# Reordered setup: weight loads split over two queues, per-use load semaphores, fewer setup buffers, and a different placing of the weighted sums in the last pair-producing slot

A Trainium2 kernel in raw Bass, reviewed for correctness before it was run.

## The reference

~~~python
import numpy as np
import jax
import jax.numpy as jnp
def _softmax(x, axis=-1):
    return jax.nn.softmax(x, axis=axis)
def _gelu(x):
    return jax.nn.gelu(x, approximate=True)
def _silu(x):
    return jax.nn.silu(x)
def _sigmoid(x):
    return jax.nn.sigmoid(x)
def _layernorm(x, axis=-1, eps=1e-05):
    m = jnp.mean(x, axis=axis, keepdims=True)
    v = jnp.var(x, axis=axis, keepdims=True)
    return (x - m) / jnp.sqrt(v + eps)
def _scatter_add(tgt, idx, src, axis=0):
    return tgt.at[idx].add(src)
def _segment_sum(src, seg, n):
    return jax.ops.segment_sum(src, seg, n)
kernel_name = 'mk_adj_resnorm_d2_adj_r2_151f9c'
def setup_inputs(seed: int=0):
    np.random.seed(seed)
    _w = jnp.asarray
    def _rec_inputs():
        import jax
        import jax.numpy as jnp
        _gk = jax.random.key(seed)
        x = -0.003407 + 1.001 * jax.random.normal(jax.random.fold_in(_gk, 1), (64, 128, 128), jnp.float32)
        _a = jax.random.bernoulli(jax.random.fold_in(_gk, 2), 0.125, (64, 128, 128))
        _a = jnp.logical_or(_a, jnp.swapaxes(_a, -1, -2))
        _a = jnp.logical_or(_a, jnp.eye(128, dtype=bool))
        _af = _a.astype(jnp.float32)
        _af = _af * jax.random.uniform(jax.random.fold_in(_gk, 3), (64, 128, 128), jnp.float32, 0.05, 1)
        adj = _af
        return (x, adj)
    x, adj = _rec_inputs()
    def _L0_gnn_setup():
        import jax, jax.numpy as jnp
        import numpy as np
        B, S, H, HID = (1, 512, 128, 128)
        LN_EPS = 1e-05
        def _layernorm(y, gamma, beta):
            mu = jnp.mean(y, axis=-1, keepdims=True)
            var = jnp.mean(jnp.square(y - mu), axis=-1, keepdims=True)
            return (y - mu) * jax.lax.rsqrt(var + LN_EPS) * gamma + beta
        key = jax.random.key(seed)
        ks = jax.random.split(key, 8)
        x = jax.random.normal(ks[0], (B, S, H), dtype=jnp.float32)
        adj = jax.random.uniform(ks[1], (B, S, S), dtype=jnp.float32)
        W1 = jax.random.normal(ks[2], (2 * H, HID), dtype=jnp.float32) / np.sqrt(2 * H)
        b1 = jnp.zeros((HID,), dtype=jnp.float32)
        W2 = jax.random.normal(ks[3], (HID, HID), dtype=jnp.float32) / np.sqrt(HID)
        b2 = jnp.zeros((HID,), dtype=jnp.float32)
        gamma = jnp.ones((HID,), dtype=jnp.float32)
        beta = jnp.zeros((HID,), dtype=jnp.float32)
        return {'x': x, 'adj': adj, 'W1': W1, 'b1': b1, 'W2': W2, 'b2': b2, 'gamma': gamma, 'beta': beta}
    _L0_gnn_all = _L0_gnn_setup()
    _L0_gnn_in = {k: v for k, v in _L0_gnn_all.items() if k in ('W1', 'b1', 'W2', 'b2', 'gamma', 'beta')}
    del _L0_gnn_all
    def _L1_gnn_setup():
        import jax, jax.numpy as jnp
        import numpy as np
        C = 128
        key = jax.random.key(seed)
        k_h, k_A, k_Ww, k_Wb, k_aw, k_ab = jax.random.split(key, 6)
        B, N = (8, 1024)
        h = jax.random.normal(k_h, (B, N, C), dtype=jnp.float32)
        A = jax.random.uniform(k_A, (B, N, N), dtype=jnp.float32)
        lim_W = 1.0 / np.sqrt(C)
        W_w = jax.random.uniform(k_Ww, (C, C), minval=-lim_W, maxval=lim_W, dtype=jnp.float32)
        W_b = jax.random.uniform(k_Wb, (C,), minval=-lim_W, maxval=lim_W, dtype=jnp.float32)
        lim_a = 1.0 / np.sqrt(2 * C)
        a_w = jax.random.uniform(k_aw, (2 * C,), minval=-lim_a, maxval=lim_a, dtype=jnp.float32)
        a_b = jax.random.uniform(k_ab, (), minval=-lim_a, maxval=lim_a, dtype=jnp.float32)
        return {'h': h, 'A': A, 'W_w': W_w, 'W_b': W_b, 'a_w': a_w, 'a_b': a_b}
    _L1_gnn_all = _L1_gnn_setup()
    _L1_gnn_in = {k: v for k, v in _L1_gnn_all.items() if k in ('W_w', 'W_b', 'a_w', 'a_b')}
    del _L1_gnn_all
    return {'x': x, 'adj': adj, 'L0_gnn_W1': _L0_gnn_in['W1'], 'L0_gnn_b1': _L0_gnn_in['b1'], 'L0_gnn_W2': _L0_gnn_in['W2'], 'L0_gnn_b2': _L0_gnn_in['b2'], 'L0_gnn_gamma': _L0_gnn_in['gamma'], 'L0_gnn_beta': _L0_gnn_in['beta'], 'L1_gnn_W_w': _L1_gnn_in['W_w'], 'L1_gnn_W_b': _L1_gnn_in['W_b'], 'L1_gnn_a_w': _L1_gnn_in['a_w'], 'L1_gnn_a_b': _L1_gnn_in['a_b']}
def reference(x, adj, L0_gnn_W1, L0_gnn_b1, L0_gnn_W2, L0_gnn_b2, L0_gnn_gamma, L0_gnn_beta, L1_gnn_W_w, L1_gnn_W_b, L1_gnn_a_w, L1_gnn_a_b):
    import jax
    import jax.numpy as jnp
    def _L0_gnn_ref(x, adj, W1, b1, W2, b2, gamma, beta):
        import jax, jax.numpy as jnp
        import numpy as np
        B, S, H, HID = (1, 512, 128, 128)
        LN_EPS = 1e-05
        def _layernorm(y, gamma, beta):
            mu = jnp.mean(y, axis=-1, keepdims=True)
            var = jnp.mean(jnp.square(y - mu), axis=-1, keepdims=True)
            return (y - mu) * jax.lax.rsqrt(var + LN_EPS) * gamma + beta
        hi = jnp.einsum('bsh,hk->bsk', x, W1[:H])
        hj = jnp.einsum('bsh,hk->bsk', x, W1[H:])
        h = jax.nn.relu(hi[:, :, None, :] + hj[:, None, :, :] + b1)
        y = jnp.einsum('bijk,kl->bijl', h, W2) + b2
        y = _layernorm(y, gamma, beta)
        out = jnp.einsum('bij,bijh->bih', adj, y)
        return out
    def _L1_gnn_ref(h, A, W_w, W_b, a_w, a_b):
        import jax, jax.numpy as jnp
        import numpy as np
        C = 128
        Wh = jnp.einsum('bnc,dc->bnd', h, W_w) + W_b
        si = Wh @ a_w[:C]
        sj = Wh @ a_w[C:]
        s = si[:, :, None] + sj[:, None, :] + a_b
        e = jnp.exp(s) * A
        alpha = e / jnp.sum(e, axis=2, keepdims=True)
        h_prime = jnp.einsum('bij,bjc->bic', alpha, h)
        return h_prime
    x = _layernorm(x + _L0_gnn_ref(x, adj, L0_gnn_W1, L0_gnn_b1, L0_gnn_W2, L0_gnn_b2, L0_gnn_gamma, L0_gnn_beta), axis=-1)
    x = _layernorm(x + _L1_gnn_ref(x, adj, L1_gnn_W_w, L1_gnn_W_b, L1_gnn_a_w, L1_gnn_a_b), axis=-1)
    return x
_drawn_inputs = setup_inputs
def setup_inputs(seed=0):
    import zlib
    import numpy as np
    out = dict(_drawn_inputs(seed))
    spreads = {'L0_gnn_b1': (0.0, 0.1),
     'L0_gnn_b2': (0.0, 0.1),
     'L0_gnn_gamma': (1.0, 0.2),
     'L0_gnn_beta': (0.0, 0.1)}
    factors = {'L1_gnn_W_w': 3.976, 'L1_gnn_W_b': 8.0, 'L1_gnn_a_w': 3.81}
    for name, (base, spread) in spreads.items():
        noise = np.random.default_rng([zlib.crc32(name.encode()), seed]).standard_normal(out[name].shape)
        drawn = base * np.exp(spread * noise) if base else spread * noise
        out[name] = jnp.asarray(drawn.astype(out[name].dtype))
    for name, factor in factors.items():
        out[name] = (out[name] * factor).astype(out[name].dtype)
    return out
~~~

## The kernel before

This version passed the check below.

~~~python
from contextlib import ExitStack
from math import sqrt
import concourse.bass as bass
from concourse import mybir
def gnn_pair_kernel(nc, x, adj, W1, b1, W2, b2, gamma, beta, Ww, Wb, aw, ab, out):
    F32 = mybir.dt.float32
    ALU = mybir.AluOpType
    ACT = mybir.ActivationFunctionType
    B, S, H = x.shape
    K = W2.shape[0]
    EPS = 1e-5
    UNIT = 8
    UNITS = S // UNIT
    QUART = 4
    QUARTS = S // QUART
    QPU = UNIT // QUART
    HRING = 4
    YRING = 5
    GROUPS, GROUP = 4, 32
    LAST = S - 1
    CHUNK = 4
    CHUNKS = GROUP // CHUNK
    POOL_WEIGHTS_UNIT, POOL_RESIDUAL_UNIT = 5, 6
    SUM_AT = {u: c for c, u in enumerate((4, 6, 7, 9, 10, 12, 13, 15))}
    ctx = ExitStack()
    with ctx:
        def sb(name, shape):
            return ctx.enter_context(nc.sbuf_tensor(name, shape, F32))
        def ps(name, shape):
            return ctx.enter_context(nc.psum_tensor(name, shape, F32))
        def sem(name):
            return ctx.enter_context(nc.semaphore(name))
        w1a, w1b = sb("w1a", [H, K]), sb("w1b", [H, K])
        w2, w2T = sb("w2", [K, K]), sb("w2T", [K, K])
        b1c, b2col, gcol = sb("b1c", [K, 1]), sb("b2col", [K, 1]), sb("gcol", [K, 1])
        beta_rows = sb("beta_rows", [S, K])
        ww, wbc = sb("ww", [K, K]), sb("wbc", [K, 1])
        a1c, a2c, abc = sb("a1c", [K, 1]), sb("a2c", [K, 1]), sb("abc", [S, 1])
        ident, ones = sb("ident", [S, S]), sb("ones", [S, S])
        house, centre = sb("house", [K, K]), sb("centre", [K, K])
        basis, basis_half = sb("basis", [K, K]), sb("basis_half", [K, K])
        b2c, b2c_rep = sb("b2c", [K, 1]), sb("b2c_rep", [K, S])
        gdiag = sb("gdiag", [K, K])
        a1rep, a2rep, wbrep, a12 = sb("a1rep", [K, S]), sb("a2rep", [K, S]), sb("wbrep", [K, S]), sb("a12", [K, 1])
        w_pair = sb("w_pair", [K, K])
        w_back = sb("w_back", [K, K])
        v1row, v2row = sb("v1row", [S, K]), sb("v2row", [S, K])
        score_c = sb("score_c", [S, 1])
        bnorm = sb("bnorm", [S, 1])
        epsc = sb("epsc", [S, 1])
        x_in, adj_in = sb("x_in", [S, 2, H]), sb("adj_in", [S, 2, S])
        x_res, adj_res = sb("x_res", [S, 2, H]), sb("adj_res", [S, 2, S])
        adj_sum, beta_part, x_beta = sb("adj_sum", [S, 1]), sb("beta_part", [S, H]), sb("x_beta", [S, H])
        s_ij, e_ij, s_terms = sb("s_ij", [S, 2]), sb("e_ij", [S, 2]), sb("s_terms", [S, 2, K])
        x1s = sb("x1s", [S, K + 1])
        vsum, vmean = sb("vsum", [S, 2]), sb("vmean", [S, 2])
        xT = sb("xT", [H, S])
        adjT, adjS = sb("adjT", [S, 2, S]), sb("adjS", [S, 2, S])
        aT, bT = sb("aT", [K, 2, S]), sb("bT", [K, 2, S])
        h = sb("h", [K, HRING, UNIT, S])
        y = sb("y", [S, 2, S, K])
        squares = ctx.enter_context(nc.sbuf_tensor("squares", [S, YRING, QUART, K], mybir.dt.bfloat16))
        q = sb("q", [S, 2, S])
        ln_v = sb("ln_v", [S, S])
        rstd = sb("rstd", [S, S])
        wz = sb("wz", [S, GROUPS, CHUNKS, GROUP])
        part = sb("part", [S, CHUNK])
        o_sb, oT_sb = sb("o_sb", [S, K]), sb("oT_sb", [K, S])
        x1e = sb("x1e", [S, K + 1])
        st1, mv1, ln1, rs1 = sb("st1", [S, 6]), sb("mv1", [S, 2]), sb("ln1", [S, 1]), sb("rs1", [S, 1])
        rz = sb("rz", [S, 1])
        st2, mv2, ln2, rs2 = sb("st2", [S, 6]), sb("mv2", [S, 2]), sb("ln2", [S, 1]), sb("rs2", [S, 1])
        x_out = sb("x_out", [S, K])
        y_ps = [ps(f"y_ps{n}", [S, QUART, K]) for n in range(YRING)]
        agg_ps = ps("agg_ps", [S, 512])
        prep_ps = tail_ps = ps("prep_ps", [S, 4, 128])
        att_ps = ps("att_ps", [S, 512])
        setup_ps = y_ps[YRING - 1]
        v = tail_ps[:, 2, :]
        x1p = att_ps[:, 2 * K:3 * K]
        z_e, z_r = att_ps[:, K + 1:K + 2], att_ps[:, K + 2:K + 3]
        x2p = att_ps[:, 3 * K:4 * K]
        s_w, s_w1 = sem("weights_loaded"), sem("first_layer_weights_loaded")
        s_const = sem("constants_built")
        s_setup_pe = sem("setup_products")
        s_setup_dve = sem("setup_vector_steps")
        s_ready = sem("setup_done")
        s_two, s_zero, s_part = sem("twos_preset"), sem("wz_zeroed"), sem("parts_marked")
        x_loaded, adj_loaded, xres_loaded, stored = (
            [sem(f"{n}_{p}") for p in range(2)] for n in ("x_loaded", "adj_loaded", "xres_loaded", "out_stored"))
        xT_sb_s, adjT_sb_s = sem("xT_in_sbuf"), sem("adjT_in_sbuf")
        ab_ps_s, ab_sb_s = sem("ab_in_psum"), sem("ab_in_sbuf")
        u_ready, h_ready = sem("preact_ready"), sem("h_ready")
        y_in_psum, y_stored, q_done = sem("y_in_psum"), sem("y_stored"), sem("q_done")
        v_ready, ln_v_ready, rstd_ready, w_ready, adjS_ready = sem("v_ready"), sem("ln_v_ready"), sem("rstd_ready"), sem("w_ready"), sem("adjS_ready")
        agg_done, o_part, o_stored, oT_ps_s, oT_sb_s, f_ps_s = sem("agg_done"), sem("o_part"), sem("o_stored"), sem("oT_in_psum"), sem("oT_in_sbuf"), sem("f_in_psum")
        x1p_ready, st1_ready, mv1_ready, ln1_ready, rs1_ready = sem("x1p_ready"), sem("st1_ready"), sem("mv1_ready"), sem("ln1_ready"), sem("rs1_ready")
        x1_ready, e_ready, x1s_ready, att_done = sem("x1_ready"), sem("exp_ready"), sem("x1s_ready"), sem("attention_in_psum")
        z_e_ready, z_r_ready = sem("row_sum_scaled"), sem("row_sum_inverted")
        rz_ready, x2p_ready, st2_ready, mv2_ready, ln2_ready, rs2_ready = sem("rz_ready"), sem("x2p_ready"), sem("st2_ready"), sem("mv2_ready"), sem("ln2_ready"), sem("rs2_ready")
        adj_sum_ready, beta_part_ready, x_beta_ready, sj_ready, si_ready = (
            sem(n) for n in ("adj_sum_ready", "beta_part_ready", "x_beta_ready", "sj_ready", "si_ready"))
        s_passed = sem("statistics_wait_passed")
        out_ready = sem("out_ready")
        def run_slots(engine, slot):
            for t in range(B + 2):
                slot(t, t // 2, t % 2, t < B, t + 1 < B, 1 <= t <= B, t >= 2, min(t, 4), t * QUARTS % YRING)
        def nth16(half, p, off):
            return (half + (p + off) // 2 + 1) * 16
        block = ctx.enter_context(nc.Block())
        @block.sync
        def _(sp):
            def load_blocks(dst, src, sem):
                for n in range(GROUPS):
                    rows = slice(n * GROUP, (n + 1) * GROUP)
                    sp.dma_start(dst[rows].rearrange("r (m c) -> r m c", c=GROUP),
                                 src[:, rows].rearrange("(m r) c -> r m c", r=GROUP)).then_inc(sem, 16)
            for b in range(2):
                load_blocks(x_in[:, b, :], x[b], x_loaded[b])
                load_blocks(adj_in[:, b, :], adj[b], adj_loaded[b])
                if b == 0:
                    sp.dma_start(w1a[:], W1[0:H, :]).then_inc(s_w1, 16)
                    sp.dma_start(w1b[:], W1[H:2 * H, :]).then_inc(s_w1, 16)
                    sp.dma_start(b1c[:], b1.rearrange("(p o) -> p o", o=1)).then_inc(s_w1, 16)
            def slot(t, half, p, pairs, prep, gather, tail, early, first_bank):
                if pairs and not (isinstance(t, int) and t + 2 >= B):
                    sp.wait_ge(xT_sb_s, t + 1)
                    load_blocks(x_in[:, p, :], x[bass.ds(t + 2, 1)].rearrange("o s h -> (o s) h"), x_loaded[p])
                    sp.wait_ge(adjT_sb_s, t + 1)
                    load_blocks(adj_in[:, p, :], adj[bass.ds(t + 2, 1)].rearrange("o s h -> (o s) h"), adj_loaded[p])
                if gather:
                    if early >= 3:
                        sp.wait_ge(x_beta_ready, t - 2)
                    sp.dma_start(x_res[:, 1 - p, :], x[bass.ds(t - 1, 1)].rearrange("o s h -> (o s) h")).then_inc(xres_loaded[1 - p], 16)
                    sp.dma_start(adj_res[:, 1 - p, :], adj[bass.ds(t - 1, 1)].rearrange("o s h -> (o s) h")).then_inc(xres_loaded[1 - p], 16)
                if tail:
                    sp.wait_ge(out_ready, t - 1)
                    sp.dma_start(out[bass.ds(t - 2, 1)].rearrange("o s h -> (o s) h"), x_out[:]).then_inc(stored[p], 16)
            run_slots(sp, slot)
            for p in range(2):
                sp.wait_ge(stored[p], 16 * (B // 2))
        @block.gpsimd
        def _(pool):
            nc.gpsimd.memset(ident[:], 0.0).then_inc(s_const, 1)
            nc.gpsimd.memset(house[:], -1.0 / (K - sqrt(K))).then_inc(s_const, 1)
            nc.gpsimd.memset(ones[:], 1.0).then_inc(s_const, 1)
            pool.wait_ge(s_const, 3)
            nc.gpsimd.affine_select(out=ident[:], in_=ident[:], compare_op=ALU.not_equal, fill=1.0, base=0,
                                    pattern=[[-1, S]], channel_multiplier=1).then_inc(s_const, 1)
            nc.gpsimd.affine_select(out=house[:], in_=house[:], compare_op=ALU.not_equal, fill=1.0 / sqrt(K),
                                    base=-(K - 1), pattern=[[0, K]], channel_multiplier=1).then_inc(s_const, 1)
            nc.gpsimd.memset(epsc[:], EPS).then_inc(s_const, 1)
            def pair_weights(t, p, early):
                pool.wait_ge(rstd_ready, t)
                pool.wait_ge(adjT_sb_s, t)
                if early >= 2:
                    pool.wait_ge(agg_done, (t - 1) * CHUNKS)
                else:
                    pool.wait_ge(s_zero, 1)
                if early >= 3:
                    pool.wait_ge(att_done, t - 2)
                flat = wz[:]
                columns = bass.AP(flat.tensor, flat.offset,
                                  [list(flat.ap[0]), [CHUNKS * GROUP, GROUPS], [GROUP + CHUNK, CHUNKS], [1, CHUNK]])
                nc.gpsimd.tensor_tensor(columns, adjT[:, 1 - p, :].rearrange("j (g c s) -> j g c s", g=GROUPS, s=CHUNK),
                                        rstd[:].rearrange("j (c s g) -> j g c s", g=GROUPS, s=CHUNK), ALU.mult).then_inc(w_ready, 1)
                nc.gpsimd.tensor_copy(adjS[:, 1 - p, :], adjT[:, 1 - p, :]).then_inc(adjS_ready, 1)
            def slot(t, half, p, pairs, prep, gather, tail, early, first_bank):
                for u in range(UNITS):
                    if gather and u == POOL_WEIGHTS_UNIT:
                        pair_weights(t, p, early)
                    if tail and u == POOL_RESIDUAL_UNIT:
                        pool.wait_ge(beta_part_ready, t - 1)
                        pool.wait_ge(xres_loaded[p], nth16(half, p, -2) * 2)
                        nc.gpsimd.tensor_tensor(x_beta[:], beta_part[:], x_res[:, p, :], ALU.add).then_inc(x_beta_ready, 1)
                    if not pairs:
                        continue
                    if early == 0 and u == HRING:
                        nc.gpsimd.memset(wz[:], 0.0).then_inc(s_zero, 1)
                    if u == 0:
                        pool.wait_ge(ab_sb_s, t + 1)
                    if not (early == 0 and u < HRING):
                        pool.wait_ge(y_in_psum, t * QUARTS + (u - HRING + 1) * QPU)
                    shape = [K, QPU, GROUPS, S]
                    a_now = aT[:, p, :].rearrange("k (g r) -> k r g", g=GROUPS)[:, u * QPU:(u + 1) * QPU, :]
                    nc.gpsimd.tensor_tensor(
                        h[:, u % HRING].rearrange("k (r g) s -> k r g s", g=GROUPS),
                        bT[:, p, :].unsqueeze(1).unsqueeze(1).broadcast_to(shape),
                        a_now.unsqueeze(3).broadcast_to(shape), ALU.add).then_inc(u_ready, 1)
            run_slots(pool, slot)
        @block.scalar
        def _(act):
            def copy(dst, src):
                return nc.scalar.activation(dst, src, ACT.Copy)
            def relu(t, u):
                act.wait_ge(u_ready, t * UNITS + u + 1)
                nc.scalar.activation(h[:, u % HRING], h[:, u % HRING], ACT.Relu).then_inc(h_ready, 1)
            col = lambda a: a.rearrange("(p o) -> p o", o=1)
            act.dma_start(b2col[:], col(b2)).then_inc(s_w, 16)
            act.dma_start(w2[:], W2[:, :]).then_inc(s_w, 16)
            act.dma_start(gcol[:], col(gamma)).then_inc(s_w, 16)
            act.dma_start(ww[:], Ww[:, :]).then_inc(s_w, 16)
            act.dma_start(wbc[:], col(Wb)).then_inc(s_w, 16)
            act.dma_start(a1c[:], col(aw[0:K])).then_inc(s_w, 16)
            act.dma_start(a2c[:], col(aw[K:2 * K])).then_inc(s_w, 16)
            act.dma_start(abc[:], ab.broadcast_to([S, 1])).then_inc(s_w, 16)
            act.dma_start(beta_rows[:], beta.rearrange("(o k) -> o k", o=1).broadcast_to([S, K])).then_inc(s_w, 16)
            nc.scalar.preload_act_table_set("natural_log_exp_and_others")
            for u in range(2):
                relu(0, u)
            def slot(t, half, p, pairs, prep, gather, tail, early, first_bank):
                for u in range(UNITS):
                    if pairs:
                        ahead = u + 2
                        if ahead < UNITS:
                            relu(t, ahead)
                        elif prep:
                            relu(t + 1, ahead - UNITS)
                    if gather and u == 1:
                        act.wait_ge(v_ready, t)
                        nc.scalar.activation(ln_v[:], v, ACT.Ln, bias=epsc[:, 0:1], scale=1.0 / K).then_inc(ln_v_ready, 1)
                        act.wait_ge(ln_v_ready, t)
                        if early >= 2:
                            act.wait_ge(w_ready, t - 1)
                        nc.scalar.activation(rstd[:], ln_v[:], ACT.Exp, scale=-0.5).then_inc(rstd_ready, 1)
                    if tail and u == 2:
                        act.wait_ge(adj_sum_ready, t - 1)
                        if early >= 3:
                            act.wait_ge(x_beta_ready, t - 2)
                        nc.scalar.activation(beta_part[:], beta_rows[:], ACT.Identity, scale=adj_sum[:, 0:1]).then_inc(beta_part_ready, 1)
                    if tail and u == 3:
                        act.wait_ge(oT_ps_s, t - 1)
                        if early >= 3:
                            act.wait_ge(f_ps_s, t - 2)
                        copy(oT_sb[:], tail_ps[:, 0, :]).then_inc(oT_sb_s, 1)
                    if tail and u == 7:
                        act.wait_ge(mv1_ready, t - 1)
                        nc.scalar.activation(ln1[:], mv1[:, 1:2], ACT.Ln, bias=epsc[:, 0:1]).then_inc(ln1_ready, 1)
                        act.wait_ge(ln1_ready, t - 1)
                        nc.scalar.activation(rs1[:], ln1[:], ACT.Exp, scale=-0.5).then_inc(rs1_ready, 1)
                    if tail and u == 9:
                        act.wait_ge(si_ready, t - 1)
                        act.wait_ge(sj_ready, t - 1)
                        if early >= 3:
                            act.wait_ge(rz_ready, t - 2)
                        nc.scalar.activation(e_ij[:], s_ij[:], ACT.Exp).then_inc(e_ready, 1)
                        act.wait_ge(e_ready, t - 1)
                        act.wait_ge(x1_ready, t - 1)
                        nc.scalar.activation(x1s[:], x1e[:], ACT.Identity, scale=e_ij[:, 1:2]).then_inc(x1s_ready, 1)
                    if tail and u == 14:
                        act.wait_ge(mv2_ready, t - 1)
                        nc.scalar.activation(ln2[:], mv2[:, 1:2], ACT.Ln, bias=epsc[:, 0:1]).then_inc(ln2_ready, 1)
                        act.wait_ge(ln2_ready, t - 1)
                        nc.scalar.activation(rs2[:], ln2[:], ACT.Exp, scale=-0.5).then_inc(rs2_ready, 1)
                    if pairs:
                        for k in range(u * QPU, (u + 1) * QPU):
                            if k == 0 and early >= 2:
                                act.wait_ge(agg_done, (t - 1) * CHUNKS)
                            if k == 0 and early == 0:
                                act.wait_ge(s_two, 2)
                            act.wait_ge(y_in_psum, t * QUARTS + k + 1)
                            copy(y[:, p, k * QUART:(k + 1) * QUART, 0:LAST],
                                 y_ps[(first_bank + k) % YRING][:, :, 0:LAST]).then_inc(y_stored, 1)
            run_slots(act, slot)
        @block.vector
        def _(dve):
            def transpose_x(b, p, loads, later):
                dve.wait_ge(x_loaded[p], loads)
                if later:
                    dve.wait_ge(ab_ps_s, b)
                nc.vector.transpose(xT[:], x_in[:, p, :]).then_inc(xT_sb_s, 1)
            def transpose_adj(b, p, loads, later):
                dve.wait_ge(adj_loaded[p], loads)
                if later:
                    dve.wait_ge(w_ready, b - 1)
                    dve.wait_ge(adjS_ready, b - 1)
                nc.vector.transpose(adjT[:, p, :], adj_in[:, p, :]).then_inc(adjT_sb_s, 1)
            def project(b, p):
                dve.wait_ge(ab_ps_s, b + 1)
                nc.vector.tensor_copy(aT[:, p, :], prep_ps[:, 2, :])
                nc.vector.tensor_scalar(bT[:, p, :], prep_ps[:, 3, :], b1c[:, 0:1], None, ALU.add).then_inc(ab_sb_s, 1)
            for p in range(2):
                nc.vector.memset(y[:, p, :, LAST:S], 2.0).then_inc(s_two, 1)
            nc.vector.memset(x1e[:], 1.0).then_inc(s_setup_dve, 1)
            transpose_x(0, 0, 16 * GROUPS, False)
            transpose_adj(0, 0, 16 * GROUPS, False)
            dve.wait_ge(s_const, 6)
            nc.vector.reduce_sum(part[:], ident[:].rearrange("p (c s) -> p s c", s=CHUNK), axis=mybir.AxisListType.X).then_inc(s_part, 1)
            nc.vector.tensor_scalar(centre[:], ident[:], -1.0 / K, None, ALU.add).then_inc(s_setup_dve, 1)
            nc.vector.tensor_tensor(basis[:], house[:], ident[:], ALU.add).then_inc(s_setup_dve, 1)
            dve.wait_ge(s_w, 16 * 9)
            nc.vector.tensor_scalar(gdiag[:], ident[:], gcol[:, 0:1], None, ALU.mult).then_inc(s_setup_dve, 1)
            nc.vector.tensor_scalar(a1rep[:], ones[:], a1c[:, 0:1], None, ALU.mult).then_inc(s_setup_dve, 1)
            nc.vector.tensor_scalar(a2rep[:], ones[:], a2c[:, 0:1], None, ALU.mult).then_inc(s_setup_dve, 1)
            nc.vector.tensor_scalar(wbrep[:], ones[:], wbc[:, 0:1], None, ALU.mult).then_inc(s_setup_dve, 1)
            nc.vector.tensor_tensor(a12[:], a1c[:], a2c[:], ALU.add).then_inc(s_setup_dve, 1)
            dve.wait_ge(s_setup_pe, 5)
            dve.wait_ge(s_setup_dve, 8)
            nc.vector.tensor_copy(b2c[:], att_ps[:, 0:1]).then_inc(s_setup_dve, 1)
            nc.vector.tensor_copy(basis[:, LAST:S], att_ps[:, 0:1]).then_inc(s_setup_dve, 1)
            dve.wait_ge(s_setup_dve, 10)
            nc.vector.tensor_scalar(b2c_rep[:], ones[:], b2c[:, 0:1], None, ALU.mult).then_inc(s_setup_dve, 1)
            nc.vector.tensor_copy(basis_half[:, 0:LAST], basis[:, 0:LAST]).then_inc(s_setup_dve, 1)
            nc.vector.tensor_scalar(basis_half[:, LAST:S], basis[:, LAST:S], 0.5, None, ALU.mult).then_inc(s_setup_dve, 1)
            nc.vector.tensor_copy(w2T[:], setup_ps[:, 0, :]).then_inc(s_setup_dve, 1)
            dve.wait_ge(s_w1, 16 * 3)
            project(0, 0)
            nc.vector.reduce_sum(vsum[:], setup_ps[:, 1:3, :], axis=mybir.AxisListType.X).then_inc(s_setup_dve, 1)
            dve.wait_ge(s_setup_dve, 15)
            nc.vector.tensor_scalar(vmean[:], vsum[:], 1.0 / K, None, ALU.mult).then_inc(s_setup_dve, 1)
            dve.wait_ge(s_setup_dve, 16)
            nc.vector.tensor_scalar(v1row[:], setup_ps[:, 1, :], vmean[:, 0:1], None, ALU.subtract).then_inc(s_ready, 1)
            nc.vector.tensor_scalar(v2row[:], setup_ps[:, 2, :], vmean[:, 1:2], None, ALU.subtract).then_inc(s_ready, 1)
            nc.vector.tensor_tensor(score_c[:], setup_ps[:, 3, 0:1], abc[:], ALU.add).then_inc(s_ready, 1)
            dve.wait_ge(s_setup_pe, 8)
            nc.vector.tensor_copy(bnorm[:], att_ps[:, 1:2]).then_inc(s_ready, 1)
            nc.vector.tensor_copy(w_pair[:], agg_ps[:, 0:K]).then_inc(s_ready, 1)
            nc.vector.tensor_copy(w_back[:], agg_ps[:, K:2 * K]).then_inc(s_ready, 1)
            dve.wait_ge(s_ready, 6)
            dve.wait_ge(s_part, 1)
            def slot(t, half, p, pairs, prep, gather, tail, early, first_bank):
                for u, e in ((u, e) for u in range(UNITS) for e in range(2 * QPU)):
                    if gather and (u, e) == (0, 0):
                        dve.wait_ge(q_done, t * QUARTS)
                        if early >= 2:
                            dve.wait_ge(ln_v_ready, t - 1)
                        nc.vector.tensor_scalar(v, q[:, 1 - p, :], bnorm[:, 0:1], 0.0, ALU.add, ALU.max).then_inc(v_ready, 1)
                    if tail and (u, e) == (1, 0):
                        dve.wait_ge(xres_loaded[p], nth16(half, p, -2) * 2)
                        if early >= 3:
                            dve.wait_ge(beta_part_ready, t - 2)
                        nc.vector.reduce_sum(adj_sum[:], adj_res[:, p, :], axis=mybir.AxisListType.X).then_inc(adj_sum_ready, 1)
                    if tail and (u, e) == (0, 0):
                        dve.wait_ge(agg_done, (t - 1) * CHUNKS)
                        if early >= 3:
                            dve.wait_ge(oT_ps_s, t - 2)
                        nc.vector.tensor_scalar(o_sb[:], agg_ps[:, 0:K], part[:, 0:1], None, ALU.mult).then_inc(o_part, 1)
                    if tail and u == 0 and 1 <= e < CHUNK:
                        dve.wait_ge(o_part, (t - 2) * (CHUNK - 1) + e)
                        nc.vector.scalar_tensor_tensor(out=o_sb[:], in0=agg_ps[:, e * K:(e + 1) * K], scalar=part[:, e:e + 1],
                                                       in1=o_sb[:], op0=ALU.mult, op1=ALU.add).then_inc(
                                                           o_stored if e == CHUNK - 1 else o_part, 1)
                    if tail and (u, e) == (5, 0):
                        dve.wait_ge(x_beta_ready, t - 1)
                        dve.wait_ge(f_ps_s, t - 1)
                        nc.vector.tensor_tensor(x1p, tail_ps[:, 1, :], x_beta[:], ALU.add).then_inc(x1p_ready, 1)
                    if tail and (u, e) == (5, 1):
                        dve.wait_ge(x1p_ready, t - 1)
                        nc.vector.bn_stats(st1[:], x1p).then_inc(st1_ready, 1)
                    if tail and (u, e) == (5, 2):
                        dve.wait_ge(st1_ready, t - 1)
                        dve.sem_inc(s_passed, 1)
                        nc.vector.bn_aggr(mv1[:], st1[:]).then_inc(mv1_ready, 1)
                    if tail and (u, e) == (7, 0):
                        dve.wait_ge(rs1_ready, t - 1)
                        nc.vector.tensor_scalar(x1e[:, 0:K], x1p, mv1[:, 0:1], rs1[:, 0:1], ALU.subtract, ALU.mult).then_inc(x1_ready, 1)
                    if tail and (u, e) == (7, 1):
                        nc.vector.tensor_tensor_reduce(out=s_terms[:, 1, :], in0=x1p, in1=v1row[:], scale=rs1[:, 0:1], scalar=0.0,
                                                       op0=ALU.mult, op1=ALU.add, accum_out=s_ij[:, 0:1]).then_inc(si_ready, 1)
                    if tail and (u, e) == (7, 2):
                        nc.vector.tensor_tensor_reduce(out=s_terms[:, 0, :], in0=x1p, in1=v2row[:], scale=rs1[:, 0:1], scalar=score_c[:, 0:1],
                                                       op0=ALU.mult, op1=ALU.add, accum_out=s_ij[:, 1:2]).then_inc(sj_ready, 1)
                    if prep and (u, e) == (6, 0):
                        transpose_x(t + 1, 1 - p, nth16(half, p, 1) * GROUPS, True)
                    if prep and (u, e) == (6, 2):
                        transpose_adj(t + 1, 1 - p, nth16(half, p, 1) * GROUPS, early >= 1)
                    if prep and (u, e) == (9, 0):
                        if early >= 1:
                            dve.wait_ge(u_ready, t * UNITS)
                        project(t + 1, 1 - p)
                    if tail and (u, e) == (11, 0):
                        dve.wait_ge(att_done, t - 1)
                        dve.wait_ge(e_ready, t - 1)
                        nc.vector.tensor_scalar(z_e, att_ps[:, K:K + 1], e_ij[:, 0:1], None, ALU.mult).then_inc(z_e_ready, 1)
                    if tail and (u, e) == (11, 1):
                        dve.wait_ge(z_e_ready, t - 1)
                        nc.vector.reciprocal(z_r, z_e).then_inc(z_r_ready, 1)
                    if tail and (u, e) == (11, 2):
                        dve.wait_ge(z_r_ready, t - 1)
                        nc.vector.tensor_scalar(rz[:], z_r, e_ij[:, 0:1], None, ALU.mult).then_inc(rz_ready, 1)
                    if tail and (u, e) == (11, 3):
                        dve.wait_ge(rz_ready, t - 1)
                        dve.wait_ge(x1_ready, t - 1)
                        nc.vector.scalar_tensor_tensor(out=x2p, in0=att_ps[:, 0:K], scalar=rz[:, 0:1], in1=x1e[:, 0:K],
                                                       op0=ALU.mult, op1=ALU.add).then_inc(x2p_ready, 1)
                    if tail and (u, e) == (12, 0):
                        dve.wait_ge(x2p_ready, t - 1)
                        nc.vector.bn_stats(st2[:], x2p).then_inc(st2_ready, 1)
                    if tail and (u, e) == (12, 1):
                        dve.wait_ge(st2_ready, t - 1)
                        dve.sem_inc(s_passed, 1)
                        nc.vector.bn_aggr(mv2[:], st2[:]).then_inc(mv2_ready, 1)
                    if tail and (u, e) == (14, 0):
                        dve.wait_ge(rs2_ready, t - 1)
                        if early >= 3:
                            dve.wait_ge(stored[1 - p], nth16(half, p, -3))
                        nc.vector.tensor_scalar(x_out[:], x2p, mv2[:, 0:1], rs2[:, 0:1], ALU.subtract, ALU.mult).then_inc(out_ready, 1)
                    if pairs:
                        k = u * QPU + e // 2
                        if e % 2 == 0:
                            dve.wait_ge(y_stored, t * QUARTS + k + 1)
                        for n in range(e % 2 * 2, e % 2 * 2 + 2):
                            i = k * QUART + n
                            last = nc.vector.tensor_tensor_reduce(
                                out=squares[:, (first_bank + k) % YRING, n, :], in0=y_ps[(first_bank + k) % YRING][:, n, :], in1=y[:, p, i, :],
                                scale=1.0, scalar=0.0, op0=ALU.mult, op1=ALU.add, accum_out=q[:, p, i:i + 1])
                        if e % 2 == 1:
                            last.then_inc(q_done, 1)
            run_slots(dve, slot)
        @block.tensor
        def _(pe):
            def mm(dst, lhsT, rhs):
                for g in range(GROUPS):
                    cols = slice(g * GROUP, (g + 1) * GROUP)
                    last = nc.tensor.matmul(dst[cols], lhsT[:, cols], rhs, start=True, stop=True, tile_position=(0, g * GROUP))
                return last
            def prep_products(b, later):
                pe.wait_ge(xT_sb_s, b + 1)
                if later:
                    pe.wait_ge(ab_sb_s, b)
                mm(prep_ps[:, 2, :], w1a[:], xT[:])
                mm(prep_ps[:, 3, :], w1b[:], xT[:]).then_inc(ab_ps_s, 1)
            pe.wait_ge(s_const, 6)
            pe.wait_ge(s_w, 16 * 9)
            pe.wait_ge(s_setup_dve, 8)
            mm(att_ps[:, 0:1], centre[:], b2col[:]).then_inc(s_setup_pe, 1)
            mm(setup_ps[:, 0, :], w2[:], ident[:]).then_inc(s_setup_pe, 1)
            mm(setup_ps[:, 1, :], a1rep[:], ww[:]).then_inc(s_setup_pe, 1)
            mm(setup_ps[:, 2, :], a2rep[:], ww[:]).then_inc(s_setup_pe, 1)
            mm(setup_ps[:, 3, 0:1], wbrep[:], a12[:]).then_inc(s_setup_pe, 1)
            pe.wait_ge(s_w1, 16 * 3)
            prep_products(0, False)
            pe.wait_ge(s_setup_dve, 14)
            mm(att_ps[:, 1:2], b2c_rep[:], b2c[:]).then_inc(s_setup_pe, 1)
            mm(agg_ps[:, 0:K], w2T[:], basis[:]).then_inc(s_setup_pe, 1)
            mm(agg_ps[:, K:2 * K], basis_half[:], gdiag[:]).then_inc(s_setup_pe, 1)
            pe.wait_ge(s_ready, 6)
            def weighted_sums(b_parity, chunk):
                y_chunk = y[:, b_parity, chunk * CHUNK * GROUPS:(chunk + 1) * CHUNK * GROUPS, :].rearrange(
                    "j (r g) m -> j r g m", g=GROUPS)
                for g in range(GROUPS):
                    last = nc.tensor.matmul(agg_ps[g * GROUP:(g + 1) * GROUP, :], wz[:, g, chunk, :], y_chunk[:, :, g, :],
                                            start=(chunk == 0), stop=(chunk == CHUNKS - 1), tile_position=(0, g * GROUP))
                last.then_inc(agg_done, 1)
            def slot(t, half, p, pairs, prep, gather, tail, early, first_bank):
                for u in range(UNITS):
                    if tail and u == 3:
                        pe.wait_ge(o_stored, t - 1)
                        if gather:
                            pe.wait_ge(ln_v_ready, t)
                        mm(tail_ps[:, 0, :], o_sb[:], ident[:]).then_inc(oT_ps_s, 1)
                    if tail and u == 5:
                        pe.wait_ge(oT_sb_s, t - 1)
                        mm(tail_ps[:, 1, :], oT_sb[:], w_back[:]).then_inc(f_ps_s, 1)
                    if prep and u == 9:
                        if tail:
                            pe.wait_ge(x1p_ready, t - 1)
                        prep_products(t + 1, True)
                    if tail and u == 11:
                        pe.wait_ge(x1s_ready, t - 1)
                        pe.wait_ge(adjS_ready, t - 1)
                        mm(att_ps[:, 0:K + 1], adjS[:, p, :], x1s[:]).then_inc(att_done, 1)
                    if pairs:
                        pe.wait_ge(h_ready, t * UNITS + u + 1)
                        for k in range(u * QPU, (u + 1) * QPU):
                            if not (early == 0 and k < YRING):
                                pe.wait_ge(q_done, t * QUARTS + k - YRING + 1)
                            for n in range(QUART):
                                last = mm(y_ps[(first_bank + k) % YRING][:, n, :], h[:, u % HRING, (k % QPU) * QUART + n, :], w_pair[:])
                            last.then_inc(y_in_psum, 1)
                    if gather and u in SUM_AT:
                        if SUM_AT[u] == 0:
                            pe.wait_ge(w_ready, t)
                            if early >= 2:
                                pe.wait_ge(o_stored, t - 1)
                        weighted_sums(1 - p, SUM_AT[u])
            run_slots(pe, slot)
_INS = ["x", "adj", "L0_gnn_W1", "L0_gnn_b1", "L0_gnn_W2", "L0_gnn_b2", "L0_gnn_gamma", "L0_gnn_beta",
        "L1_gnn_W_w", "L1_gnn_W_b", "L1_gnn_a_w", "L1_gnn_a_b"]
def kernel(**inputs):
    import numpy as _np
    import concourse.bacc as _bacc
    from concourse import mybir as _mybir
    from concourse.bass_utils import run_bass_kernel_spmd as _run
    nc = _bacc.Bacc("TRN2", target_bir_lowering=False, num_devices=1)
    arrays, args = {}, []
    for name in _INS:
        a = _np.ascontiguousarray(inputs[name])
        if a.ndim == 0:
            a = a.reshape(1, 1)
        arrays[f"in_{name}_dram"] = a
        args.append(nc.dram_tensor(f"in_{name}_dram", a.shape, _mybir.dt.from_np(a.dtype), kind="ExternalInput").ap())
    out = nc.dram_tensor("out_dram", inputs["x"].shape, _mybir.dt.float32, kind="ExternalOutput").ap()
    gnn_pair_kernel(nc, *args, out)
    r = _run(nc, [arrays], core_ids=[0])
    return r.results[0]["out_dram"]
~~~

## The change

The change shortens the time until the first pair products. The first x block and the weights are loaded from both the SP and ACT queues, grouped under separate semaphores by first use, and the projection of batch 0 is moved ahead of the remaining setup. Replicated columns become zero-step stationary operands, the halved basis column becomes a per-partition scale `halves`, and `gdiag` moves to ScalarE, so several vector steps and buffers disappear. In the last pair-producing slot, the weighted sums after unit 10 are held until the end of unit 15 so that they do not delay the remaining pair products.

~~~diff
--- before.py
+++ after.py
@@ -20,8 +20,9 @@
     LAST = S - 1
     CHUNK = 4
     CHUNKS = GROUP // CHUNK
     POOL_WEIGHTS_UNIT, POOL_RESIDUAL_UNIT = 5, 6
+    SUMS_HELD = 10
     SUM_AT = {u: c for c, u in enumerate((4, 6, 7, 9, 10, 12, 13, 15))}
     ctx = ExitStack()
     with ctx:
         def sb(name, shape):
@@ -37,24 +38,23 @@
         ww, wbc = sb("ww", [K, K]), sb("wbc", [K, 1])
         a1c, a2c, abc = sb("a1c", [K, 1]), sb("a2c", [K, 1]), sb("abc", [S, 1])
         ident, ones = sb("ident", [S, S]), sb("ones", [S, S])
         house, centre = sb("house", [K, K]), sb("centre", [K, K])
-        basis, basis_half = sb("basis", [K, K]), sb("basis_half", [K, K])
-        b2c, b2c_rep = sb("b2c", [K, 1]), sb("b2c_rep", [K, S])
+        basis = sb("basis", [K, K])
+        b2c = sb("b2c", [K, 1])
         gdiag = sb("gdiag", [K, K])
-        a1rep, a2rep, wbrep, a12 = sb("a1rep", [K, S]), sb("a2rep", [K, S]), sb("wbrep", [K, S]), sb("a12", [K, 1])
         w_pair = sb("w_pair", [K, K])
         w_back = sb("w_back", [K, K])
         v1row, v2row = sb("v1row", [S, K]), sb("v2row", [S, K])
         score_c = sb("score_c", [S, 1])
         bnorm = sb("bnorm", [S, 1])
-        epsc = sb("epsc", [S, 1])
+        epsc, halves = sb("epsc", [S, 1]), sb("halves", [K, 1])
         x_in, adj_in = sb("x_in", [S, 2, H]), sb("adj_in", [S, 2, S])
         x_res, adj_res = sb("x_res", [S, 2, H]), sb("adj_res", [S, 2, S])
         adj_sum, beta_part, x_beta = sb("adj_sum", [S, 1]), sb("beta_part", [S, H]), sb("x_beta", [S, H])
         s_ij, e_ij, s_terms = sb("s_ij", [S, 2]), sb("e_ij", [S, 2]), sb("s_terms", [S, 2, K])
         x1s = sb("x1s", [S, K + 1])
-        vsum, vmean = sb("vsum", [S, 2]), sb("vmean", [S, 2])
+        vmean = sb("vmean", [S, 2])
         xT = sb("xT", [H, S])
         adjT, adjS = sb("adjT", [S, 2, S]), sb("adjS", [S, 2, S])
         aT, bT = sb("aT", [K, 2, S]), sb("bT", [K, 2, S])
         h = sb("h", [K, HRING, UNIT, S])
@@ -79,9 +79,11 @@
         v = tail_ps[:, 2, :]
         x1p = att_ps[:, 2 * K:3 * K]
         z_e, z_r = att_ps[:, K + 1:K + 2], att_ps[:, K + 2:K + 3]
         x2p = att_ps[:, 3 * K:4 * K]
-        s_w, s_w1 = sem("weights_loaded"), sem("first_layer_weights_loaded")
+        s_w1, s_w2 = sem("first_layer_loaded"), sem("second_layer_loaded")
+        s_w, s_beta = sem("other_weights_loaded"), sem("beta_loaded")
+        s_gdiag, s_pair = sem("gamma_diagonal_built"), sem("pair_matrix_ready")
         s_const = sem("constants_built")
         s_setup_pe = sem("setup_products")
         s_setup_dve = sem("setup_vector_steps")
         s_ready = sem("setup_done")
@@ -106,23 +108,33 @@
             for t in range(B + 2):
                 slot(t, t // 2, t % 2, t < B, t + 1 < B, 1 <= t <= B, t >= 2, min(t, 4), t * QUARTS % YRING)
         def nth16(half, p, off):
             return (half + (p + off) // 2 + 1) * 16
+        def col(a):
+            return a.rearrange("(p o) -> p o", o=1)
+        def load_block(engine, n, dst, src, sem):
+            rows = slice(n * GROUP, (n + 1) * GROUP)
+            engine.dma_start(dst[rows].rearrange("r (m c) -> r m c", c=GROUP),
+                             src[:, rows].rearrange("(m r) c -> r m c", r=GROUP)).then_inc(sem, 16)
         block = ctx.enter_context(nc.Block())
         @block.sync
         def _(sp):
             def load_blocks(dst, src, sem):
                 for n in range(GROUPS):
-                    rows = slice(n * GROUP, (n + 1) * GROUP)
-                    sp.dma_start(dst[rows].rearrange("r (m c) -> r m c", c=GROUP),
-                                 src[:, rows].rearrange("(m r) c -> r m c", r=GROUP)).then_inc(sem, 16)
-            for b in range(2):
-                load_blocks(x_in[:, b, :], x[b], x_loaded[b])
-                load_blocks(adj_in[:, b, :], adj[b], adj_loaded[b])
-                if b == 0:
-                    sp.dma_start(w1a[:], W1[0:H, :]).then_inc(s_w1, 16)
-                    sp.dma_start(w1b[:], W1[H:2 * H, :]).then_inc(s_w1, 16)
-                    sp.dma_start(b1c[:], b1.rearrange("(p o) -> p o", o=1)).then_inc(s_w1, 16)
+                    load_block(nc.sync, n, dst, src, sem)
+            for n in range(2):
+                load_block(nc.sync, n, x_in[:, 0, :], x[0], x_loaded[0])
+            sp.dma_start(w1a[:], W1[0:H, :]).then_inc(s_w1, 16)
+            sp.dma_start(b1c[:], col(b1)).then_inc(s_w1, 16)
+            sp.dma_start(b2col[:], col(b2)).then_inc(s_w2, 16)
+            sp.dma_start(wbc[:], col(Wb)).then_inc(s_w, 16)
+            sp.dma_start(a1c[:], col(aw[0:K])).then_inc(s_w, 16)
+            sp.dma_start(a2c[:], col(aw[K:2 * K])).then_inc(s_w, 16)
+            sp.dma_start(abc[:], ab.broadcast_to([S, 1])).then_inc(s_w, 16)
+            load_blocks(adj_in[:, 0, :], adj[0], adj_loaded[0])
+            sp.dma_start(beta_rows[:], beta.rearrange("(o k) -> o k", o=1).broadcast_to([S, K])).then_inc(s_beta, 16)
+            load_blocks(x_in[:, 1, :], x[1], x_loaded[1])
+            load_blocks(adj_in[:, 1, :], adj[1], adj_loaded[1])
             def slot(t, half, p, pairs, prep, gather, tail, early, first_bank):
                 if pairs and not (isinstance(t, int) and t + 2 >= B):
                     sp.wait_ge(xT_sb_s, t + 1)
                     load_blocks(x_in[:, p, :], x[bass.ds(t + 2, 1)].rearrange("o s h -> (o s) h"), x_loaded[p])
@@ -149,8 +161,10 @@
                                     pattern=[[-1, S]], channel_multiplier=1).then_inc(s_const, 1)
             nc.gpsimd.affine_select(out=house[:], in_=house[:], compare_op=ALU.not_equal, fill=1.0 / sqrt(K),
                                     base=-(K - 1), pattern=[[0, K]], channel_multiplier=1).then_inc(s_const, 1)
             nc.gpsimd.memset(epsc[:], EPS).then_inc(s_const, 1)
+            nc.gpsimd.affine_select(out=halves[:], in_=ones[:, 0:1], compare_op=ALU.not_equal, fill=0.5,
+                                    base=-(K - 1), pattern=[[0, 1]], channel_multiplier=1).then_inc(s_const, 1)
             def pair_weights(t, p, early):
                 pool.wait_ge(rstd_ready, t)
                 pool.wait_ge(adjT_sb_s, t)
                 if early >= 2:
@@ -194,19 +208,18 @@
                 return nc.scalar.activation(dst, src, ACT.Copy)
             def relu(t, u):
                 act.wait_ge(u_ready, t * UNITS + u + 1)
                 nc.scalar.activation(h[:, u % HRING], h[:, u % HRING], ACT.Relu).then_inc(h_ready, 1)
-            col = lambda a: a.rearrange("(p o) -> p o", o=1)
-            act.dma_start(b2col[:], col(b2)).then_inc(s_w, 16)
-            act.dma_start(w2[:], W2[:, :]).then_inc(s_w, 16)
+            for n in range(2, GROUPS):
+                load_block(nc.scalar, n, x_in[:, 0, :], x[0], x_loaded[0])
+            act.dma_start(w1b[:], W1[H:2 * H, :]).then_inc(s_w1, 16)
+            act.dma_start(w2[:], W2[:, :]).then_inc(s_w2, 16)
             act.dma_start(gcol[:], col(gamma)).then_inc(s_w, 16)
             act.dma_start(ww[:], Ww[:, :]).then_inc(s_w, 16)
-            act.dma_start(wbc[:], col(Wb)).then_inc(s_w, 16)
-            act.dma_start(a1c[:], col(aw[0:K])).then_inc(s_w, 16)
-            act.dma_start(a2c[:], col(aw[K:2 * K])).then_inc(s_w, 16)
-            act.dma_start(abc[:], ab.broadcast_to([S, 1])).then_inc(s_w, 16)
-            act.dma_start(beta_rows[:], beta.rearrange("(o k) -> o k", o=1).broadcast_to([S, K])).then_inc(s_w, 16)
             nc.scalar.preload_act_table_set("natural_log_exp_and_others")
+            act.wait_ge(s_const, 7)
+            act.wait_ge(s_w, 16 * 6)
+            nc.scalar.activation(gdiag[:], ident[:], ACT.Identity, scale=gcol[:, 0:1]).then_inc(s_gdiag, 1)
             for u in range(2):
                 relu(0, u)
             def slot(t, half, p, pairs, prep, gather, tail, early, first_bank):
                 for u in range(UNITS):
@@ -224,8 +237,10 @@
                             act.wait_ge(w_ready, t - 1)
                         nc.scalar.activation(rstd[:], ln_v[:], ACT.Exp, scale=-0.5).then_inc(rstd_ready, 1)
                     if tail and u == 2:
                         act.wait_ge(adj_sum_ready, t - 1)
+                        if early == 2:
+                            act.wait_ge(s_beta, 16)
                         if early >= 3:
                             act.wait_ge(x_beta_ready, t - 2)
                         nc.scalar.activation(beta_part[:], beta_rows[:], ACT.Identity, scale=adj_sum[:, 0:1]).then_inc(beta_part_ready, 1)
                     if tail and u == 3:
@@ -281,43 +296,35 @@
                 nc.vector.tensor_scalar(bT[:, p, :], prep_ps[:, 3, :], b1c[:, 0:1], None, ALU.add).then_inc(ab_sb_s, 1)
             for p in range(2):
                 nc.vector.memset(y[:, p, :, LAST:S], 2.0).then_inc(s_two, 1)
             nc.vector.memset(x1e[:], 1.0).then_inc(s_setup_dve, 1)
-            transpose_x(0, 0, 16 * GROUPS, False)
-            transpose_adj(0, 0, 16 * GROUPS, False)
-            dve.wait_ge(s_const, 6)
-            nc.vector.reduce_sum(part[:], ident[:].rearrange("p (c s) -> p s c", s=CHUNK), axis=mybir.AxisListType.X).then_inc(s_part, 1)
+            dve.wait_ge(s_const, 7)
             nc.vector.tensor_scalar(centre[:], ident[:], -1.0 / K, None, ALU.add).then_inc(s_setup_dve, 1)
             nc.vector.tensor_tensor(basis[:], house[:], ident[:], ALU.add).then_inc(s_setup_dve, 1)
-            dve.wait_ge(s_w, 16 * 9)
-            nc.vector.tensor_scalar(gdiag[:], ident[:], gcol[:, 0:1], None, ALU.mult).then_inc(s_setup_dve, 1)
-            nc.vector.tensor_scalar(a1rep[:], ones[:], a1c[:, 0:1], None, ALU.mult).then_inc(s_setup_dve, 1)
-            nc.vector.tensor_scalar(a2rep[:], ones[:], a2c[:, 0:1], None, ALU.mult).then_inc(s_setup_dve, 1)
-            nc.vector.tensor_scalar(wbrep[:], ones[:], wbc[:, 0:1], None, ALU.mult).then_inc(s_setup_dve, 1)
-            nc.vector.tensor_tensor(a12[:], a1c[:], a2c[:], ALU.add).then_inc(s_setup_dve, 1)
-            dve.wait_ge(s_setup_pe, 5)
-            dve.wait_ge(s_setup_dve, 8)
-            nc.vector.tensor_copy(b2c[:], att_ps[:, 0:1]).then_inc(s_setup_dve, 1)
-            nc.vector.tensor_copy(basis[:, LAST:S], att_ps[:, 0:1]).then_inc(s_setup_dve, 1)
-            dve.wait_ge(s_setup_dve, 10)
-            nc.vector.tensor_scalar(b2c_rep[:], ones[:], b2c[:, 0:1], None, ALU.mult).then_inc(s_setup_dve, 1)
-            nc.vector.tensor_copy(basis_half[:, 0:LAST], basis[:, 0:LAST]).then_inc(s_setup_dve, 1)
-            nc.vector.tensor_scalar(basis_half[:, LAST:S], basis[:, LAST:S], 0.5, None, ALU.mult).then_inc(s_setup_dve, 1)
-            nc.vector.tensor_copy(w2T[:], setup_ps[:, 0, :]).then_inc(s_setup_dve, 1)
+            nc.vector.reduce_sum(part[:], ident[:].rearrange("p (c s) -> p s c", s=CHUNK), axis=mybir.AxisListType.X).then_inc(s_part, 1)
+            transpose_x(0, 0, 16 * GROUPS, False)
             dve.wait_ge(s_w1, 16 * 3)
             project(0, 0)
-            nc.vector.reduce_sum(vsum[:], setup_ps[:, 1:3, :], axis=mybir.AxisListType.X).then_inc(s_setup_dve, 1)
-            dve.wait_ge(s_setup_dve, 15)
-            nc.vector.tensor_scalar(vmean[:], vsum[:], 1.0 / K, None, ALU.mult).then_inc(s_setup_dve, 1)
-            dve.wait_ge(s_setup_dve, 16)
+            dve.wait_ge(s_setup_pe, 2)
+            dve.wait_ge(s_setup_dve, 3)
+            nc.vector.tensor_copy(basis[:, LAST:S], att_ps[:, 0:1]).then_inc(s_setup_dve, 1)
+            nc.vector.tensor_copy(b2c[:], att_ps[:, 0:1]).then_inc(s_setup_dve, 1)
+            nc.vector.tensor_copy(w2T[:], setup_ps[:, 0, :]).then_inc(s_setup_dve, 1)
+            dve.wait_ge(s_setup_pe, 3)
+            nc.vector.tensor_copy(w_pair[:], agg_ps[:, 0:K]).then_inc(s_pair, 1)
+            dve.wait_ge(s_setup_pe, 8)
+            nc.vector.tensor_copy(bnorm[:], att_ps[:, 1:2]).then_inc(s_ready, 1)
+            nc.vector.reduce_sum(setup_ps[:, 3, 2:4], setup_ps[:, 1:3, :], axis=mybir.AxisListType.X).then_inc(s_setup_dve, 1)
+            dve.wait_ge(s_w, 16 * 6)
+            nc.vector.tensor_tensor(score_c[:], setup_ps[:, 3, 0:1], abc[:], ALU.add).then_inc(s_ready, 1)
+            dve.wait_ge(s_setup_dve, 7)
+            nc.vector.tensor_scalar(vmean[:], setup_ps[:, 3, 2:4], 1.0 / K, None, ALU.mult).then_inc(s_setup_dve, 1)
+            nc.vector.tensor_scalar(w_back[:], agg_ps[:, K:2 * K], halves[:, 0:1], None, ALU.mult).then_inc(s_ready, 1)
+            dve.wait_ge(s_setup_dve, 8)
             nc.vector.tensor_scalar(v1row[:], setup_ps[:, 1, :], vmean[:, 0:1], None, ALU.subtract).then_inc(s_ready, 1)
             nc.vector.tensor_scalar(v2row[:], setup_ps[:, 2, :], vmean[:, 1:2], None, ALU.subtract).then_inc(s_ready, 1)
-            nc.vector.tensor_tensor(score_c[:], setup_ps[:, 3, 0:1], abc[:], ALU.add).then_inc(s_ready, 1)
-            dve.wait_ge(s_setup_pe, 8)
-            nc.vector.tensor_copy(bnorm[:], att_ps[:, 1:2]).then_inc(s_ready, 1)
-            nc.vector.tensor_copy(w_pair[:], agg_ps[:, 0:K]).then_inc(s_ready, 1)
-            nc.vector.tensor_copy(w_back[:], agg_ps[:, K:2 * K]).then_inc(s_ready, 1)
-            dve.wait_ge(s_ready, 6)
+            transpose_adj(0, 0, 16 * GROUPS, False)
+            dve.wait_ge(s_ready, 5)
             dve.wait_ge(s_part, 1)
             def slot(t, half, p, pairs, prep, gather, tail, early, first_bank):
                 for u, e in ((u, e) for u in range(UNITS) for e in range(2 * QPU)):
                     if gather and (u, e) == (0, 0):
@@ -408,34 +415,43 @@
                             last.then_inc(q_done, 1)
             run_slots(dve, slot)
         @block.tensor
         def _(pe):
-            def mm(dst, lhsT, rhs):
+            def mm(dst, lhsT, rhs, start=True, stop=True):
                 for g in range(GROUPS):
                     cols = slice(g * GROUP, (g + 1) * GROUP)
-                    last = nc.tensor.matmul(dst[cols], lhsT[:, cols], rhs, start=True, stop=True, tile_position=(0, g * GROUP))
+                    last = nc.tensor.matmul(dst[cols], lhsT[:, cols], rhs, start=start, stop=stop, tile_position=(0, g * GROUP))
                 return last
             def prep_products(b, later):
                 pe.wait_ge(xT_sb_s, b + 1)
                 if later:
                     pe.wait_ge(ab_sb_s, b)
                 mm(prep_ps[:, 2, :], w1a[:], xT[:])
                 mm(prep_ps[:, 3, :], w1b[:], xT[:]).then_inc(ab_ps_s, 1)
-            pe.wait_ge(s_const, 6)
-            pe.wait_ge(s_w, 16 * 9)
-            pe.wait_ge(s_setup_dve, 8)
+            def replicated(column):
+                return column[:, 0:1].broadcast_to([K, S])
+            pe.wait_ge(s_const, 7)
+            pe.wait_ge(s_w1, 16 * 3)
+            prep_products(0, False)
+            pe.wait_ge(s_w2, 16 * 2)
+            pe.wait_ge(s_setup_dve, 2)
             mm(att_ps[:, 0:1], centre[:], b2col[:]).then_inc(s_setup_pe, 1)
             mm(setup_ps[:, 0, :], w2[:], ident[:]).then_inc(s_setup_pe, 1)
-            mm(setup_ps[:, 1, :], a1rep[:], ww[:]).then_inc(s_setup_pe, 1)
-            mm(setup_ps[:, 2, :], a2rep[:], ww[:]).then_inc(s_setup_pe, 1)
-            mm(setup_ps[:, 3, 0:1], wbrep[:], a12[:]).then_inc(s_setup_pe, 1)
-            pe.wait_ge(s_w1, 16 * 3)
-            prep_products(0, False)
-            pe.wait_ge(s_setup_dve, 14)
-            mm(att_ps[:, 1:2], b2c_rep[:], b2c[:]).then_inc(s_setup_pe, 1)
+            pe.wait_ge(s_setup_dve, 6)
             mm(agg_ps[:, 0:K], w2T[:], basis[:]).then_inc(s_setup_pe, 1)
-            mm(agg_ps[:, K:2 * K], basis_half[:], gdiag[:]).then_inc(s_setup_pe, 1)
-            pe.wait_ge(s_ready, 6)
+            mm(att_ps[:, 1:2], replicated(b2c), b2c[:]).then_inc(s_setup_pe, 1)
+            pe.wait_ge(s_gdiag, 1)
+            pe.wait_ge(s_pair, 1)
+            mm(agg_ps[:, K:2 * K], basis[:], gdiag[:]).then_inc(s_setup_pe, 1)
+            pe.wait_ge(s_w, 16 * 6)
+            mm(setup_ps[:, 1, :], replicated(a1c), ww[:]).then_inc(s_setup_pe, 1)
+            mm(setup_ps[:, 2, :], replicated(a2c), ww[:]).then_inc(s_setup_pe, 1)
+            mm(setup_ps[:, 3, 0:1], replicated(wbc), a1c[:], stop=False)
+            mm(setup_ps[:, 3, 0:1], replicated(wbc), a2c[:], start=False).then_inc(s_setup_pe, 1)
+            def sums_behind(t, u):
+                if t == B - 1 and u > SUMS_HELD:
+                    return range(SUM_AT[SUMS_HELD] + 1, CHUNKS) if u == UNITS - 1 else ()
+                return (SUM_AT[u],) if u in SUM_AT else ()
             def weighted_sums(b_parity, chunk):
                 y_chunk = y[:, b_parity, chunk * CHUNK * GROUPS:(chunk + 1) * CHUNK * GROUPS, :].rearrange(
                     "j (r g) m -> j r g m", g=GROUPS)
                 for g in range(GROUPS):
@@ -464,17 +480,19 @@
                         pe.wait_ge(h_ready, t * UNITS + u + 1)
                         for k in range(u * QPU, (u + 1) * QPU):
                             if not (early == 0 and k < YRING):
                                 pe.wait_ge(q_done, t * QUARTS + k - YRING + 1)
+                            if early == 0 and k == YRING - 1:
+                                pe.wait_ge(s_ready, 5)
                             for n in range(QUART):
                                 last = mm(y_ps[(first_bank + k) % YRING][:, n, :], h[:, u % HRING, (k % QPU) * QUART + n, :], w_pair[:])
                             last.then_inc(y_in_psum, 1)
-                    if gather and u in SUM_AT:
-                        if SUM_AT[u] == 0:
+                    for chunk in sums_behind(t, u) if gather else ():
+                        if chunk == 0:
                             pe.wait_ge(w_ready, t)
                             if early >= 2:
                                 pe.wait_ge(o_stored, t - 1)
-                        weighted_sums(1 - p, SUM_AT[u])
+                        weighted_sums(1 - p, chunk)
             run_slots(pe, slot)
 _INS = ["x", "adj", "L0_gnn_W1", "L0_gnn_b1", "L0_gnn_W2", "L0_gnn_b2", "L0_gnn_gamma", "L0_gnn_beta",
         "L1_gnn_W_w", "L1_gnn_W_b", "L1_gnn_a_w", "L1_gnn_a_b"]
 def kernel(**inputs):
~~~

## The check

The check is the build for the chip, then a run in the instruction-level simulator with its race detector on. The run must end, and the outputs must be finite and agree with the reference within bounds. The ways it can end:

A. it passes
B. a data race: two accesses to the same memory (SBUF, PSUM or DRAM) that nothing orders, a PSUM bank conflict among them
C. a semaphore race: a wait that different increments can meet, or an increment or clear that is not ordered with a wait and can change what the wait sees
D. deadlock or hang: instructions wait on each other for ever, whether the build finds the cycle, the simulator stops, or the run times out
E. NaN or inf turns up in an output or on the way
F. wrong values: finite, but they differ from the reference by more than the check allows
G. a read of memory that was never written or still holds another tile's data, or an access out of bounds
H. the build refuses the kernel: no space, an operand or instruction that the hardware rules do not allow, or a check of the builder such as low-precision accumulation
I. the chip stops the program with an error

## The review, before the run

**Load counts.**
- `x_loaded[0]` gets two blocks from SP and two from ACT, so 64. `transpose_x(0, 0, 16 * GROUPS, False)` waits for 64, and no reload is issued before `xT_sb_s` reaches 1.
- `s_w1` gets w1a and b1c from SP and w1b from ACT: 48, waited at 48.
- `s_w2` gets b2col and w2: 32, waited at 32.
- `s_w` gets wbc, a1c, a2c, abc from SP and gcol, ww from ACT: 96, waited at `16 * 6`.
- `s_beta` is 16. ACT waits for it at `early == 2`, which is slot 2, the first use of `beta_rows`.

Every wait is for the full total, so mixing two queues on one semaphore leaves no ambiguity.

**Setup counters.**
- `s_const`: seven Pool increments. The seventh is `halves`, which reads `ones` after the wait for 3.
- `s_setup_dve`: x1e 1, centre 2, basis 3, last basis column 4, b2c 5, w2T 6, sums 7, vmean 8. The waits at 2, 3, 6, 7 and 8 each name the producer they need.
- `s_setup_pe`: centred b2 1, w2T 2, pair product 3, norm 4, back product 5, v1 6, v2 7, score 8. DVE waits at 2, 3 and 8.
- `s_ready`: bnorm, score_c, w_back, v1row, v2row make five. PE and DVE wait for 5.

**Cycles.** The chain alternates PE and DVE: xT, prep, project, pe 2, dve 6, pe 3, `s_pair`, pe 8, `s_ready`. ACT's `s_gdiag` depends only on loads and constants. SP's initial loads wait for nothing. No cycle exists.

**PSUM banks.**
- `agg_ps`: PE writes columns K:2K only after `pe.wait_ge(s_pair, 1)`, so DVE's read of columns 0:K is over. `w_back` is read after pe 8, and the next PE write is in slot 1.
- `att_ps`: the norm product follows dve 6, after both copies of column 0.
- `setup_ps` is `y_ps[4]`: products 1 to 3 follow the w2T copy. Pair products now start before DVE has finished setup, but banks 0 to 3 are separate. At k = 4, PE runs `pe.wait_ge(s_ready, 5)`, which follows the last read by `v2row`. `first_bank` is 0 in slot 0, so k = 4 is exactly bank 4.
- `prep_ps`: DVE's `project` read overlaps PE writes only to other banks.

**Operands no longer covered by the old `s_ready` wait.** `w_pair` is ordered by `s_pair` before slot 0. `w_back` is first used in slot 2, after the k = 4 wait. The later `transpose_adj` still precedes `adjT_sb_s`, which Pool waits for in slot 1.

**Accumulation.** The score is two matmuls into `setup_ps[:, 3, 0:1]`, the first with `stop=False` and the second with `start=False`. In each quadrant nothing else starts between them, so the second adds to a set column. Clearing written-bits leaves the data of v1 and v2 intact (the Trainium skill, "PSUM — Partial Sum Buffer"). The row sums go to unused columns 2:4 of the same region by one DVE instruction with one PSUM input.

**Algebra.** `basis.T @ gdiag` with row K-1 scaled by 0.5 equals the old `basis_half` product. The `affine_select` for `halves` fills 0.5 only at partition K-1. wb·a1 + wb·a2 replaces wb·(a1+a2).

**Held sums.** At t = 63, chunks 0 to 4 run by unit 10, and unit 15 runs `range(5, 8)`. That is still eight increments. `wz` is rewritten only after `agg_done` reaches 504, `o_sb` waits for the same count, and slot 64 has no pairs to overwrite y. Nothing in slot 63 waits for a partial count of that slot.

**Least trusted place.** `replicated(...)`, a zero-step stationary operand sliced to 32 columns. Each column slice reads the same [K, 1] values, and no rule on the pages forbids step 0, but its acceptance by the builder is not shown by earlier code. The rewritten bank 4 hand-over is second, and the k = 4 wait closes it.

A 90%, B 3%, C 1.5%, D 1%, E 0.5%, F 1%, G 1%, H 1.5%, I 0.5%.

Forecast: A.

## The result

The version passed the check. It also gave the right result on a Trainium2 chip.

## Which parts matter

Each of these was run through the same check:

- the change without its part at lines 198 to 228 (from `col = lambda a: a.rearrange("(p o) -> p o", o=1)`) of the kernel before: failed with a data race ("RaceCondition: Single-core race (core 0) / WRITE(b2col) without proper synchronization with prior op WRITE(b2col) that updates other_weights_loaded to 16, but this WRITE only waited on other_weights_loaded >= 0. Both are SDMA packets (numbered per (queue, engine) ring, over the whole run, in the order their producers registered them): prior is packets on HWDGE queue of Activation (qActDynamicHW) engines 0,1,2,3,4,5,6,7,8,9,10,11,12,13,14,15 (#0 on engine 0); current is packets on HWDGE queue of SP (qSPDynamicHW) engines 0,1,2,3,4,5,6,7,8,9,10,11,12,13,14")

## Why

The change opens risk in four places. One is decided by a run with a part left out; the others are closed by code that can be read.

**One load per weight tile.** SP now issues `sp.dma_start(b2col[:], col(b2)).then_inc(s_w2, 16)`, and the part at lines 198 to 228 takes the old load of `b2col` off ACT. Without that part, both queues write `b2col` and nothing orders them. The detector reported exactly this pair: an Activation packet group under `other_weights_loaded`, then an SP one that "only waited on other_weights_loaded >= 0". In the full change every weight tile has one load. Each of these semaphores is waited for at the whole total of its setup loads: 64 for `x_loaded[0]`, 48 for `s_w1`, 32 for `s_w2`, 96 for `s_w`, 16 for `s_beta`. A full total is the only value that means all the data has landed, so two queues may share a semaphore.

**Bank 4 as setup scratch.** `setup_ps` is `y_ps[YRING - 1]`, and pair products now start before DVE has finished its setup. In slot 0 `first_bank` is 0, so bank 4 is first filled at k = 4. There PE runs `pe.wait_ge(s_ready, 5)`. The five increments come from `bnorm`, `score_c`, `w_back`, `v1row` and `v2row`. The row sums and `vmean`, which also touch this bank, come before `v1row` through `dve.wait_ge(s_setup_dve, 8)`. Without the k = 4 wait, PE could write the bank while DVE still reads it (not run). The same wait covers `w_back`, which PE first reads in slot 2.

**Two products in `agg_ps`.** PE writes columns K to 2K only after `pe.wait_ge(s_pair, 1)`, so DVE has finished copying `w_pair` from columns 0 to K. The columns are disjoint, but the bank is the same. The Trainium skill, "PSUM — Partial Sum Buffer", states that two engines collide by bank and quadrant, not by address. Dropping this wait would therefore have exposed a conflict (not run).

**Held sums.** In slot 63 chunks 0 to 4 are issued by unit 10, and unit 15 issues `range(5, 8)`. `agg_done` still gains eight and reaches 504. The waits for `(t - 1) * CHUNKS` in slot 64 ask for 504, and no wait asks for a count inside slot 63. Slot 64 has no pairs, so nothing overwrites `y`. A range that started one chunk later would have left 503 and a hang (not run).

**Numbers.** The 0.5 of the old `basis_half` column becomes a scale of row K-1 of the product, through `halves`. That is the same matrix. The zero-step stationary operands feed `bnorm` and `v2row`, both of which affect the output, and the output agreed.

**What the evidence does not settle.** The values hardly test `score_c` and `v1row`. `score_c` is the same for every row, so it scales all of `e_ij[:, 1:2]` by one factor, which the row sum divides out. `e_ij[:, 0:1]`, which comes from `v1row`, is multiplied into both `z_e` and `rz` and cancels. An error in the two-step score product with `stop=False` and `start=False` could therefore pass the comparison. It is right by reading: the second product follows the first in each quadrant with no other start between them. The waits on `s_pair` and on `s_ready` at k = 4 were not left out in any run. The wait on `s_beta` lies in the part at lines 198 to 228, but the run without that part was reported for `b2col` and says nothing about it. The need for the first two rests on reading.

## On a chip

The kernel also gave the right result on a Trainium2 chip, so the zero-step stationary operands and the early pair products are not left to the simulator alone. A right result on a chip does not prove every ordering under other timing; that rests on the semaphore waits in the code. The chip's values leave `score_c` untested for the same reason as the simulator's, by the code.

## The review in hindsight

The forecast was right. A main step was the bank hand-over: "`first_bank` is 0 in slot 0, so k = 4 is exactly bank 4", together with the count of five `s_ready` increments. It tied a new overlap between PE and DVE to a line that orders it.

The load list counted each weight tile's load once and a full total for each wait. One load per weight tile is the property that broke in the run without the ACT part.

The place it trusted least, `replicated(...)`, held in the build, in the simulator and on the chip.

One step could have gone further. Under accumulation it showed that the second score matmul adds to the first, but it did not follow `score_c` to the output. There the constant cancels, so agreement with the reference says little about that product.

## What to carry to other kernels

When loads move from one issuing queue to another, check that no bytes of a destination tile are now loaded by both with nothing that orders the two loads: here the additions on SP without the removals on ACT failed as a race on `b2col`. When work is allowed to start before setup ends, find each PSUM bank that setup borrows, compute the first trip that reuses it, and look for a wait there that covers the last setup access, read or write. Guard by bank and quadrant rather than by column, as the skill's PSUM page requires.
